# A change to a kernel

A Trainium2 kernel in raw Bass. Each change is traced through the code before it is run; then its result is given, and at the end why.

## The inputs

From the reference program:

~~~python
kernel_name = 'mk_adj_preln_d2_adj_r2_a82a8f'
~~~

The reference program's inputs, by name, type and shape:

~~~text
x: float32 [4096, 256]
adj: float32 [4096, 4096]
L0_gnn_ptr: int32 [33]
L0_gnn_Wq: float32 [256, 256]
L0_gnn_bq: float32 [256]
L0_gnn_Wk: float32 [256, 256]
L0_gnn_bk: float32 [256]
L0_gnn_Wv: float32 [256, 256]
L0_gnn_bv: float32 [256]
L1_gnn_W: float32 [256, 256]
~~~

## The kernel

This version passes the check below. Parts that the changes do not touch are left out, as marked.

~~~python
import math
import concourse.bass as bass
from concourse import mybir
from contextlib import ExitStack
from dataclasses import dataclass
F32 = mybir.dt.float32
BF16 = mybir.dt.bfloat16
F32R = mybir.dt.float32r
I32 = mybir.dt.int32
ALU = mybir.AluOpType
ACT = mybir.ActivationFunctionType
AX = mybir.AxisListType
P = 128
# ... lines 14 to 33 left out
    def tile(self, half):
        return self.m + half * self.par
def step_at(n):
    return Step(n, n // 2, n % 2, (n // 2) % 2)
def graph_layers_kernel(nc, x, adj, ptr, Wq, bq, Wk, bk, Wv, bv, W, out):
    N, D = x.shape
    T = N // P
    HT = T // 2
    KD = D // P
    CH = 512
    BPC = CH // P
    NG = N // CH
    HALF = N // 2
    HC = HALF // CH
    NPTR = ptr.shape[0]
# ... lines 49 to 56 left out
    XW = D + 2
    HALFWAY = HT // 2
# ... lines 59 to 61 left out
    HALF_SCALE = 0.5 / float(D) ** 0.5
# ... lines 63 to 68 left out
    with ctx:
        def sb(name, shape, dt=F32):
            return ctx.enter_context(nc.sbuf_tensor(name, shape, dt))
        def sem(name):
            return ctx.enter_context(nc.semaphore(name))
# ... lines 74 to 77 left out
        w1 = sb("w1", [P, KD, D])
        bqk = sb("bqk", [P, 2, KD])
        junk = sb("junk", [P, 4, D], BF16)
        ident = sb("ident", [P, P])
        ident_b = sb("ident_b", [P, P], BF16)
        ones_b = sb("ones_b", [P, P], BF16)
        graph_col = sb("graph_col", [P, T])
# ... lines 85 to 87 left out
        ptr_f = sb("ptr_f", [P, NPTR])
        in_upper = sb("in_upper", [P, NPTR])
        below_end = sb("below_end", [P, NPTR])
        borders = sb("borders", [P, HT])
        border_hit = sb("border_hit", [P, HT])
        checks = sb("checks", [P, 4])
        fast = sb("fast", [P, 1], I32)
# ... lines 95 to 102 stand in the diff
        neg_top = sb("neg_top", [P, 2, 2])
        esum = sb("esum", [P, 2, 2, 2])
        tot = sb("tot", [P, 2])
# ... lines 106 to 112 left out
        v = [sb(f"v{i}", [P, T]) for i in range(9)]
        rec = sb("rec", [P, T])
        turn = sb("turn", [P, T])
# ... lines 116 to 121 stand in the diff
                             ("adjU", N * 4), ("small", 57 * P * 4)):
            region[name] = at
            at += -(-size_b // 32) * 32
        def place(name, shape, where, offset=0, dt=F32):
            return nc.alloc_sbuf_tensor_at(name, shape, dt, offset=region[where] + offset)
        values = place("values", [P, T, XW], "values")
# ... lines 128 to 134 stand in the diff
        def place_small(name, shape, dt=F32):
            words = 1
            for n in shape[1:]:
                words *= n
            first = next(small)
            for _ in range(-(-words // P) - 1):
                next(small)
            return place(name, shape, "small", first, dt)
        probT = place_small("probT", [P, 2, BPC, P])
        xt = place_small("xt", [P, 2, 2, D])
        x1 = place_small("x1", [P, 2, 2, XW])
        cent = place_small("cent", [P, 2, D])
# ... lines 147 to 153 stand in the diff
        far_part = place_small("far_part", [P, P])
        near_part = place_small("near_part", [P, P])
        q_low = place_small("q_low", [P, KD, P])
        stage_at = next(small)
        q_hi = place("q_hi", [P, KD, P], "small", stage_at, F32R)
        q_lo = place("q_lo", [P, KD, P], "small", stage_at + KD * P * 4, F32R)
        keysU_hi = place("keysU_hi", [P, KD, HALF], "keys", 0, F32R)
        keysU_lo = place("keysU_lo", [P, KD, HALF], "keys", KD * HALF * 4, F32R)
# ... lines 162 to 169 stand in the diff
        mask_c = place("mask_c", [P, CH], "scores")
        factor_c = place("factor_c", [P, CH], "scores", CH * 4)
        near_c = place("near_c", [P, CH], "scores", 2 * CH * 4)
        product = place("product", [P, T, XW], "low")
        X_hi = place("X_hi", [P, T, XW], "qx", 0, F32R)
# ... lines 175 to 185 left out
        qx_v = qx[:, :, :].rearrange("p (g j) c -> p g j c", j=BPC)
# ... lines 187 to 195 left out
        val_v = values[:, :, :].rearrange("p (g j) d -> p g j d", j=BPC)
        graph_t = graph_row[:, :].rearrange("p (t c) -> p t c", c=P)
        adjL_t = adjL[:, :, :].rearrange("p a (t c) -> p a t c", c=P)
        adjL_q = adjL[:, :, :].rearrange("p a (s f) -> p a s f", s=QD)
        first_adj = [adjL_q[:, 0], adj_1[:, :, :], adjL_q[:, 1], adj_3[:, :, :]]
        def psum(name, banks):
# ... lines 202 to 215 stand in the diff
        s_const = sem("vector_constants_ready")
        s_wt_ps = sem("weights_turned")
        s_wt_hi = sem("turned_weights_high_ready")
        s_wt = sem("turned_weights_ready")
        s_diag = sem("diag_ready")
        s_grow_ps = sem("graph_row_in_psum")
        s_grow = sem("graph_row_copied")
        s_fast = sem("path_chosen")
        s_var = sem("variance_ready")
        s_std = sem("deviation_ready")
        s_norm = sem("normalised")
        s_hT_ps = sem("h_turned")
        s_hT_hi = sem("hT_high_ready")
# ... lines 229 to 235 stand in the diff
        s_beside = sem("adj_upper_rest_in")
        s_adjL = [sem("adj_lower_in0"), sem("adj_lower_in1")]
        s_xt = [sem("x_pair_in0"), sem("x_pair_in1")]
# ... lines 239 to 241 left out
        s_qk_used = sem("scores_read")
        s_seen = sem("waits_carried_for_reduces")
        s_sync_seen = sem("waits_carried_for_addresses")
        s_maxU = sem("upper_maximum_ready")
        s_maxL = sem("lower_maximum_ready")
        s_expB = sem("upper_rest_exp_done")
        s_expU = sem("upper_exp_done")
# ... lines 249 to 268 left out
        g_qk_used = sem("general_scores_read")
# ... lines 270 to 296 left out
        def wait(eng, s, value):
            if not isinstance(value, int) or value > 0:
                eng.wait_ge(s, value)
# ... lines 300 to 326 left out
            return 16 * (s.n // 2 + 1) if isinstance(s.n, int) else s.n * 8 - 8 * s.par + 16
        block = ctx.enter_context(nc.Block())
        @block.sync
# ... lines 330 to 344 stand in the diff
            with sp.Fori(0, (NG - 2) // 2) as i:
                x_group(2 * i + 2, 0)
                x_group(2 * i + 3, 1)
            def x_pair(s):
                wait(sp, s_x1, 2 * s.n - 2)
                sp.dma_start(xt[:, s.par], x_halves[s.tile(HALFWAY)]).then_inc(s_xt[s.par], 16)
            def x1_store(s):
                sp.wait_ge(s_csq, s.n + 1)
                sp.dma_start(x1_halves[s.tile(HALFWAY)], x1[:, s.par]).then_inc(s_x1_out[s.par], 16)
# ... lines 354 to 362 left out
            def mean_adj(t, to, arrived):
                for a in (0, 2, 1, 3):
                    sp.dma_start(to[a * RB:(a + 1) * RB], adj_q[t, a]).then_inc(arrived, 16)
            sp.wait_ge(s_fast, 1)
            flag = sp.value_load(fast[0:1, 0:1], min_val=0, max_val=1)
            with sp.If(flag > 0):
                sp.dma_start(adjU[:, HALF:N], adj_t[HT][:, HALF:N]).then_inc(s_window, 16)
                sp.dma_start(adjU[:, 0:HALF], adj_t[HT][:, 0:HALF]).then_inc(s_beside, 16)
                sp.dma_start(adjL[:, 0], adj_t[0]).then_inc(s_adjL[0], 16)
                sp.wait_ge(s_v_ps, 2 * NG)
                def step(s):
                    nxt = s.plus(1)
                    if is_step(s, HT - 1):
# ... lines 376 to 379 left out
                        sp.wait_ge(s_qk_used, (HC + 1) * (HT - 1) + HC)
                        mean_adj(1, first_adj[1], d_adj_1)
                    else:
                        wait(sp, s_expL, s.n)
                        sp.dma_start(adjL[:, nxt.par], adj_t[nxt.tile(HALFWAY)]).then_inc(s_adjL[nxt.par], 16)
                        sp.wait_ge(s_qk_used, (HC + 1) * s.n + HC)
# ... lines 386 to 404 left out
            with sp.Else():
                sp.wait_ge(s_v_ps, 2 * NG)
                def pair(s):
                    x_pair(s)
                    for slot in range(2):
                        wait(sp, s_pT_ps, (2 * s.n + slot) * NG)
                        sp.dma_start(adjL[:, 0], adj_t[s.tile(HALFWAY) + HT * slot]).then_inc(g_adj, 16)
# ... lines 412 to 433 left out
            for g in range(NG):
                if g * BPC < FIRST_BATCH:
                    sp.wait_ge(s_out_first, g + 1)
                else:
                    sp.wait_ge(s_out, g + 1 - FIRST_BATCH // BPC)
                sp.dma_start(out_g[g], res[:, g * BPC:(g + 1) * BPC, 0:D]).then_inc(s_stored, 16)
            sp.wait_ge(s_stored, 16 * NG)
        @block.gpsimd
        def _(pool):
            pool.iota(row_no_i[:, :], pattern=[[P, T]], base=0, channel_multiplier=1).then_inc(s_rows, 1)
            pool.memset(ident[:, :], 0.0).then_inc(s_ident, 1)
            pool.memset(ones_b[:, :], 1.0).then_inc(s_ident, 1)
            pool.wait_ge(s_ident, 2)
            pool.affine_select(out=ident[:, :], in_=ident[:, :], compare_op=ALU.not_equal, fill=1.0, base=0,
                               pattern=[[-1, P]], channel_multiplier=1).then_inc(s_ident, 1)
            pool.memset(rec[:, :], 1.0)
            pool.memset(turn[:, :], 0.0)
# ... lines 451 to 457 stand in the diff
                always(pool)
                pool.tensor_copy(q_hi[:, :, :].rearrange("p k c -> p (k c)"), qx[:, t, 0:D])
                pool.drain()
                pool.tensor_tensor(q_lo[:, :, :].rearrange("p k c -> p (k c)"), qx[:, t, 0:D],
                                   q_hi[:, :, :].rearrange("p k c -> p (k c)").bitcast(F32), ALU.subtract)\
# ... lines 463 to 466 left out
            def points_whole(pieces):
                pool.wait_ge(s_scale, 1)
                for m, u in pieces:
# ... lines 470 to 475 left out
                    pool.tensor_tensor(X_lo[:, t, 0:D], product[:, t, 0:D], X_hi[:, t, 0:D].bitcast(F32),
                                       ALU.subtract).then_inc(s_early, 1)
# ... lines 478 to 486 left out
            with pool.If(flag > 0):
                def stage_pair(s):
                    wait(pool, s_qk, (HC + 1) * s.n)
                    stage(s.tile(HALFWAY) + HT)
                    stage_low(s.tile(HALFWAY))
                def mask_lower(s):
# ... lines 493 to 495 left out
                    pool.tensor_scalar(same[:, s.par, :], graph_t[:, low, :], graph_col[:, bass.ds(low, 1)], None,
                                       ALU.is_equal).then_inc(s_same, 1)
                    pool.drain()
                    wait(pool, s_maxL, s.n)
# ... lines 500 to 519 left out
                    if is_step(s, HT - 1):
                        points_whole(EARLY_PIECES[-4:])
# ... lines 522 to 528 stand in the diff
                def pair(s):
                    for slot in range(2):
                        wait(pool, g_qk, NG * (2 * s.n + slot))
                        stage(s.tile(HALFWAY) + HT * slot)
                        stage_low(s.tile(HALFWAY) + HT * slot)
                steps(pool, pair)
                points_whole(EARLY_PIECES)
                mean_part()
# ... lines 537 to 557 stand in the diff
                                            ident[:, :])
                last.then_inc(s_hT_ps, 1)
            def three(dst, a, b, a_cols, b_cols, k_first=True, k_last=True):
                for n, (i, j) in enumerate(((0, 0), (0, 1), (1, 0))):
# ... lines 562 to 608 stand in the diff
                wait(pe, s_mx, taken)
                for slot in range(2):
                    for k in range(KD):
                        last = pe.transpose(bank[b][:, (slot * KD + k) * P:(slot * KD + k + 1) * P],
                                            cent[:, slot, k * P:(k + 1) * P], ident[:, :])
# ... lines 614 to 623 left out
            def mean_chunk(t, par, q, n):
                if q == 0 and after(t, 3):
                    wait(pe, d_nom, t - 1)
# ... lines 627 to 717 left out
            with pe.Else():
                pe.wait_ge(s_v, 2 * NG)
                def pair(s):
                    for slot in range(2):
                        n = 2 * s.n + slot
                        pe.wait_ge(s_q, 2 * n + 2)
                        for c in range(NG):
                            wait(pe, g_qk_used, NG * n + c - 1)
# ... lines 726 to 736 left out
                        for c in range(NG):
                            wait(pe, s_pT, NG * n + c - 1)
# ... lines 739 to 743 left out
                            if c == 0:
                                wait(pe, s_x1, n - 1)
# ... lines 746 to 759 left out
                mean_part()
        @block.scalar
# ... lines 762 to 806 stand in the diff
                act.wait_ge(s_cT_ps, s.n + 1)
                act.copy(centT[:, s.mp].rearrange("p k u (h a) c -> p h a (k u) c", a=2)[:, :, s.par],
                         bank[b][:, :].rearrange("p (h n c) -> p h n c", h=2, c=RB)).then_inc(s_cT, 1)
            def cent_squares(s):
                act.wait_ge(s_cent, 2 * s.n + 2)
                always(act)
                for slot in range(2):
                    last = act.activation(junk[:, slot], cent[:, slot], ACT.Square,
                                          accum_out=x1[:, s.par, slot, D + 1:D + 2])
                last.then_inc(s_csq, 1)
            def product_out(s, b=7, to=product_slots):
# ... lines 818 to 821 left out
                for slot in range(2):
                    act.activation(junk[:, 2 + slot], bank[b][:, slot * D:(slot + 1) * D], ACT.Square,
                                   accum_out=sq2[:, kept + slot:kept + slot + 1])
                act.copy(to[:, two, s.m, 0:D], bank[b][:, :].rearrange("p (h d) -> p h d", h=2)).then_inc(s_mx, 1)
                act.drain()
                act.copy(msq_slots[:, two, s.m], sq2[:, kept:kept + 2]).then_inc(s_msq, 1)
            done = [0]
            def asked():
                done[0] += 1
                act.wait_ge(s_f, done[0])
# ... lines 832 to 835 left out
            def product_roots(batch):
                c = BATCH_COLS[batch]
                act.wait_ge(s_msq, 2 * BATCH_END[batch])
                act.activation(quarters(roots[:, 2])[c], msq_slots[c], ACT.Sqrt).then_inc(s_fa, 1)
            def points_high(m):
                for u in range(QD):
                    t = u * PAIRS + m
                    act.activation(X_hi[:, t, 0:D], product[:, t, 0:D], ACT.Copy, scale=v[8][:, t:t + 1]).then_inc(s_hi, 1)
            def point_logs(batch):
# ... lines 845 to 847 left out
                act.activation(quarters(v[5][:, :])[c], quarters(v[3][:, :])[c], ACT.Ln, scale=-1.0,
                               bias=ones[:, 0:1]).then_inc(s_fa, 1)
# ... lines 850 to 860 left out
            def mean_part():
# ... lines 862 to 931 left out
                for fn, src, dst in FINISH_FUNCTIONS:
                    function(fn, src, dst, mean_sq, slice(FIRST_BATCH, T))
            with act.If(flag > 0):
                def exp_upper_rest(s):
                    act.wait_ge(s_maxU, s.n + 1)
                    act.activation(adjU[:, 0:HALF], adjU[:, 0:HALF], ACT.Exp, scale=2.0 * FAR,
# ... lines 938 to 944 stand in the diff
                                   bias=neg_top[:, s.par, 0:1], accum_out=esum[:, s.par, 0, 1:2]).then_inc(s_own, 1)
                def exp_lower(s):
                    act.activation(adjL[:, s.par], adjL[:, s.par], ACT.Exp, scale=2.0 * FAR,
                                   bias=neg_top[:, s.par, 0:1], accum_out=esum[:, s.par, 0, 0:1]).then_inc(s_expL, 1)
                def step(s):
                    last_step = is_step(s, HT - 1)
                    for c in range(HC + 1):
# ... lines 952 to 962 left out
                        act.wait_ge(s_pT_ps, (HC + 1) * s.n + c + 1)
                        wait(act, s_pv, (HC + 1) * s.n + c - 1)
# ... lines 965 to 1004 left out
            with act.Else():
                def pair(s):
                    for slot in range(2):
                        n = 2 * s.n + slot
                        act.wait_ge(g_max, n + 1)
                        act.activation(adjL[:, 0, :], adjL[:, 0, :], ACT.Exp, scale=2.0, bias=neg_top[:, s.par, slot:slot + 1],
                                       accum_out=esum[:, s.par, slot, 0:1]).then_inc(g_exp, 1)
                        for c in range(NG):
                            act.wait_ge(s_pT_ps, NG * n + c + 1)
                            wait(act, s_pv, NG * n + c - 1)
# ... lines 1015 to 1023 left out
                act.copy(product[:, :, 0:D], qx[:, :, 0:D]).then_inc(g_moved, 1)
# ... lines 1025 to 1031 left out
                    adj_high(n)
                act.wait_ge(s_norms[1], 16 * QD * (PAIRS - BATCH_END[0]))
                norm_roots(1)
# ... lines 1035 to 1062 stand in the diff
                dve.memset(borders[:, i:i + 1], float((i + 1) * P))
            dve.wait_ge(s_rows, 1)
# ... lines 1065 to 1132 stand in the diff
                wait(dve, s_x1_out[s.par], 16 * s.m)
                dve.scalar_tensor_tensor(out=x1[:, s.par, slot, 0:D], in0=bank[b][:, 0:D], scalar=tot[:, slot:slot + 1],
                                         in1=xt[:, s.par, slot], op0=ALU.mult, op1=ALU.add).then_inc(s_x1, 1)
            def centre(s):
# ... lines 1137 to 1144 left out
                wait(dve, s_cT_ps, s.n)
                wait(dve, s_csq, s.n)
# ... lines 1147 to 1417 left out
            with dve.If(flag > 0):
                def scores_upper(s, between=None):
                    dve.wait_ge(s_window, 16 * s.n + 16)
                    wait(dve, s_pT_ps, (HC + 1) * (s.n - 2) + HC)
                    for c in range(HC):
                        if c >= 2 and between is not None:
                            between(c)
                        dve.wait_ge(s_qk, (HC + 1) * s.n + c + 1)
                        dve.sem_inc(s_seen, 1)
                        dve.tensor_tensor_reduce(out=scores[:, s.par, c * CH:(c + 1) * CH],
                                                 in0=adjU[:, HALF + c * CH:HALF + (c + 1) * CH],
                                                 in1=bank[1 + (s.par * (HC + 1) + c) % 2][:, :], scale=1.0,
                                                 scalar=-3.0e38, op0=ALU.add, op1=ALU.max,
                                                 accum_out=mx[:, c:c + 1]).then_inc(s_qk_used, 1)
                def scores_lower(s):
# ... lines 1433 to 1451 stand in the diff
                    dve.drain()
                    wait(dve, s_pT_ps, (HC + 1) * (s.n - 1))
                    dve.sem_inc(s_seen, 1)
                    dve.tensor_tensor_reduce(out=own[:, s.par, :], in0=far_part[:, :], in1=near_part[:, :], scale=1.0,
                                             scalar=-3.0e38, op0=ALU.add, op1=ALU.max, accum_out=top[:, :])
# ... lines 1457 to 1524 left out
            with dve.Else():
                def pair(s):
                    for slot in range(2):
                        n = 2 * s.n + slot
                        dve.wait_ge(g_adj, 16 * n + 16)
                        for c in range(NG):
                            cols = slice(c * CH, (c + 1) * CH)
                            dve.tensor_scalar(mask_c[:, :], graph_row[:, cols],
                                              graph_col[:, bass.ds(s.tile(HALFWAY) + HT * slot, 1)], None, ALU.is_equal)
# ... lines 1534 to 1540 stand in the diff
                            dve.tensor_tensor_reduce(out=adjL[:, 0, cols], in0=adjL[:, 0, cols], in1=near_c[:, :], scale=1.0,
                                                     scalar=-3.0e38, op0=ALU.add, op1=ALU.max, accum_out=mx[:, c:c + 1])
                            dve.drain()
                        dve.tensor_reduce(top[:, :], mx[:, 0:NG], AX.X, ALU.max)
                        dve.drain()
                        dve.tensor_scalar(neg_top[:, s.par, slot:slot + 1], top[:, :], -2.0, None, ALU.mult).then_inc(g_max, 1)
                        dve.wait_ge(g_exp, n + 1)
                        for c in range(NG):
                            cols = slice(c * CH, (c + 1) * CH)
                            dve.tensor_scalar(mask_c[:, :], graph_row[:, cols],
                                              graph_col[:, bass.ds(s.tile(HALFWAY) + HT * slot, 1)], None, ALU.is_equal)
# ... lines 1552 to 1589 left out
~~~

## The check

Each version is built for the chip and then run in the instruction-level simulator with its race detector on. The run must end, and the outputs must be finite and agree with the reference within bounds. A version can fail by a data race, a semaphore race, a deadlock, NaN or inf, wrong values, a read of memory that it has not written, or a refusal by the build. The simulator fills memory that was never written with NaN and refuses most reads of bytes that still belong to an earlier tile.

## Change 1, to the kernel above

~~~diff
--- before.py
+++ after.py
@@ -95,8 +95,8 @@
         ln_eps = sb("ln_eps", [P, 1])
         ones = sb("ones", [P, 1])
         bnst = sb("bnst", [P, BPC, 6])
-        mv = sb("mv", [P, BPC, 2])
-        rstd = sb("rstd", [P, BPC])
+        mv = sb("mv", [P, 2, BPC, 2])
+        rstd = sb("rstd", [P, 2, BPC])
         mx = sb("mx", [P, 8])
         top = sb("top", [P, 1])
         least = sb("least", [P, 1])
@@ -116,6 +116,8 @@
         sgn = sb("sgn", [P, 2, 2])
         size = sb("size", [P, 2, 2])
         norms_in = sb("norms_in", [P, T, 2])
+        bias_q, row_w = sgn[:, 0, :], size
+        up_bias = mx[:, HC:HC + 2]
         region, at = {}, -(-nc.sbuf_base // 32) * 32
         for name, size_b in (("keys", 2 * KD * HALF * 4), ("low", HT * XW * 4), ("values", T * XW * 4), ("qx", T * XW * 4),
                              ("graph", N * 2), ("adjL", 2 * N * 4), ("scores", 2 * HALF * 4),
@@ -128,7 +130,7 @@
         qx = place("qx", [P, T, XW], "qx")
         graph_row = place("graph_row", [P, N], "graph", dt=BF16)
         xin = place("xin", [P, 2, BPC, D], "adjL", N * 4)
-        w_raw = place("w_raw", [P, 3, KD, D], "scores")
+        w_raw = place("w_raw", [P, 3, KD, D], "keys")
         counts = place("counts", [P, T, NPTR], "adjU")
         border_eq = place("border_eq", [P, HT, NPTR], "adjL")
         small = iter(range(0, 57 * P * 4, P * 4))
@@ -147,7 +149,7 @@
         centT_at = next(small)
         small = iter(range(centT_at + 2 * KD * QD * P * 4, 57 * P * 4, P * 4))
         centT = place("centT", [P, 2, KD, QD, QD, RB], "small", centT_at)
-        bv_row = place("bv_row", [P, 2, D], "small", centT_at)
+        bv_row = place("bv_row", [P, XW], "small", centT_at)
         diag = place("diag", [P, 2, CH], "small", centT_at + 2 * D * 4, BF16)
         own = place_small("own", [P, 2, P])
         same = place_small("same", [P, 2, P])
@@ -162,8 +164,8 @@
         keysL = place("keysL", [P, HT, XW], "low")
         hT_hi = place("hT_hi", [P, 2, KD, CH], "scores", 0, F32R)
         hT_lo = place("hT_lo", [P, 2, KD, CH], "scores", 2 * KD * CH * 4, F32R)
-        wT_hi = place("wT_hi", [P, 3, KD, D], "adjL", N * 4 + 2 * BPC * D * 4, F32R)
-        wT_lo = place("wT_lo", [P, 3, KD, D], "small", 0, F32R)
+        wT_hi = place("wT_hi", [P, 2, KD, XW], "adjL", N * 4 + 2 * BPC * D * 4, F32R)
+        wT_lo = place("wT_lo", [P, 2, KD, XW], "small", 0, F32R)
         adjL = place("adjL", [P, 2, N], "adjL")
         adjU = place("adjU", [P, N], "adjU")
         scores = place("scores", [P, 2, HALF], "scores")
@@ -202,14 +204,24 @@
             return ctx.enter_context(nc.psum_tensor(name, [P, banks * CH], F32))
         bank0, bank12, bank34, bank5, bank67 = (
             psum(name, n) for name, n in (("bank0", 1), ("bank12", 2), ("bank34", 2), ("bank5", 1), ("bank67", 2)))
+        value_banks = [a[:, :].rearrange("p (j c) -> p j c", j=2)[:, :, 0:XW] for a in (bank34, bank67)]
         bank = [bank0[:, :], bank12[:, 0:CH], bank12[:, CH:2 * CH], bank34[:, 0:CH], bank34[:, CH:2 * CH],
                 bank5[:, :], bank67[:, 0:CH], bank67[:, CH:2 * CH]]
         turned = [bank12[:, :], turned_1[:, :], bank34[:, :], turned_3[:, :]]
         mean_bank = [bank[5], bank[0]]
         first_mean_bank = [bank[5], bank[6], bank[7], bank[0]]
         s_ptr = sem("ptr_in")
-        s_w = sem("weights_in")
-        s_small = sem("biases_and_last_weights_in")
+        s_wqk = sem("weights_of_queries_and_keys_in")
+        s_wv = sem("weights_of_values_in")
+        s_bias = sem("biases_of_queries_and_keys_in")
+        s_bv = sem("bias_of_values_in")
+        s_w1 = sem("last_weights_in")
+        s_wide = sem("query_bias_spread")
+        s_fold_ps = sem("folded_weights_in_psum")
+        s_rest_ps = sem("folded_biases_in_psum")
+        s_col = sem("graph_numbers_ready")
+        s_rstd = sem("reciprocal_deviation_ready")
+        s_kl = sem("lower_keys_ready")
         s_xin = [sem("x_group_in0"), sem("x_group_in1")]
         s_ident = sem("ident_ready")
         s_rows = sem("row_numbers_ready")
@@ -229,7 +241,6 @@
         s_hT = sem("hT_ready")
         s_kq_ps = sem("keys_queries_in_psum")
         s_kq = sem("keys_queries_copied")
-        s_key_lo = sem("upper_keys_low_ready")
         s_v_ps = sem("values_in_psum")
         s_v = sem("values_copied")
         s_window = sem("adj_upper_window_in")
@@ -330,15 +341,15 @@
         def _(sp):
             sp.dma_start(ptr_i[:, :], ptr.rearrange("(a k) -> a k", a=1).partition_broadcast(P)).then_inc(s_ptr, 16)
             sp.dma_start(xin[:, 0], x_g[0]).then_inc(s_xin[0], 16)
-            for n, w in enumerate((Wq, Wk, Wv)):
-                sp.dma_start(w_raw[:, n], w.rearrange("(h p) d -> p h d", p=P)).then_inc(s_w, 16)
+            sp.dma_start(w_raw[:, 0], Wq.rearrange("(h p) d -> p h d", p=P)).then_inc(s_wqk, 16)
+            sp.dma_start(w_raw[:, 1], Wk.rearrange("(h p) d -> p h d", p=P)).then_inc(s_wqk, 16)
+            sp.dma_start(w_raw[:, 2], Wv.rearrange("(h p) d -> p h d", p=P)).then_inc(s_wv, 16)
             with nc.allow_non_contiguous_dma(reason="biases, one column each"):
-                sp.dma_start(bqk[:, 0], bq.rearrange("(h p) -> p h", p=P)).then_inc(s_small, 16)
-                sp.dma_start(bqk[:, 1], bk.rearrange("(h p) -> p h", p=P)).then_inc(s_small, 16)
-            for j in range(2):
-                sp.dma_start(bv_row[:, j], bv.rearrange("(a d) -> a d", a=1).partition_broadcast(P)).then_inc(s_small, 16)
-            sp.dma_start(w1[:, :, :], W.rearrange("(k p) d -> p k d", p=P)).then_inc(s_small, 16)
+                sp.dma_start(bqk[:, 0], bq.rearrange("(h p) -> p h", p=P)).then_inc(s_bias, 16)
+                sp.dma_start(bqk[:, 1], bk.rearrange("(h p) -> p h", p=P)).then_inc(s_bias, 16)
+            sp.dma_start(bv_row[:, 0:D], bv.rearrange("(a d) -> a d", a=1).partition_broadcast(P)).then_inc(s_bv, 16)
             sp.dma_start(xin[:, 1], x_g[1]).then_inc(s_xin[1], 16)
+            sp.dma_start(w1[:, :, :], W.rearrange("(k p) d -> p k d", p=P)).then_inc(s_w1, 16)
             def x_group(g, par):
                 sp.wait_ge(s_hT_ps, g - 1)
                 sp.dma_start(xin[:, par], x_g[g]).then_inc(s_xin[par], 16)
@@ -451,7 +462,30 @@
             pool.drain()
             pool.tensor_copy(X_hi[:, :, D + 1], rec[:, :])
             pool.tensor_copy(X_lo[:, :, D + 1], turn[:, :])
-            pool.wait_ge(s_kq, 2 * KD * NG // 2 + KD)
+            def normalise(g):
+                par = g % 2
+                pool.wait_ge(s_rstd, g + 1)
+                for j in range(BPC):
+                    last = pool.tensor_scalar(xin[:, par, j, :], xin[:, par, j, :], mv[:, par, j, 0:1],
+                                              rstd[:, par, j:j + 1], ALU.subtract, ALU.mult)
+                last.then_inc(s_norm, 1)
+            def diagonal(g):
+                pool.wait_ge(s_col, 1)
+                wait(pool, s_grow_ps, g - 1)
+                for j in range(BPC):
+                    t = g * BPC + j
+                    last = pool.tensor_scalar(diag[:, g % 2, j * P:(j + 1) * P], ident_b[:, :],
+                                              graph_col[:, t:t + 1], None, ALU.mult)
+                last.then_inc(s_diag, 1)
+            normalise(0)
+            normalise(1)
+            diagonal(0)
+            for g in range(NG):
+                if g < NG - 2:
+                    normalise(g + 2)
+                if g < NG - 1:
+                    diagonal(g + 1)
+            pool.wait_ge(s_kq, KD * (NG // 2 + 1))
             pool.wait_ge(s_fast, 1)
             flag = pool.value_load(fast[0:1, 0:1], min_val=0, max_val=1)
             def stage(t):
@@ -522,7 +556,7 @@
                 stage_pair(step_at(0))
                 pool.wait_ge(s_grow, NG)
                 mask_lower(step_at(0))
-                pool.wait_ge(s_kq, 2 * KD * NG)
+                pool.wait_ge(s_kq, KD * NG)
                 steps(pool, step)
                 mean_part()
             with pool.Else():
@@ -537,21 +571,41 @@
         @block.tensor
         def _(pe):
             pe.wait_ge(s_ident, 3)
-            pe.wait_ge(s_w, 16 * 3)
-            for n in range(3):
+            pe.wait_ge(s_wqk, 16 * 2)
+            for k in range(KD):
                 for h in range(KD):
-                    for k in range(KD):
-                        last = pe.transpose(bank[2 + n][:, k * D + h * P:k * D + (h + 1) * P],
-                                            w_raw[:, n, h, k * P:(k + 1) * P], ident[:, :])
-                last.then_inc(s_wt_ps, 1)
+                    last = pe.matmul(bank[2][:, k * D:(k + 1) * D], w_raw[:, 0, h, k * P:(k + 1) * P], w_raw[:, 1, h, :],
+                                     start=(h == 0), stop=(h == KD - 1))
+            last.then_inc(s_fold_ps, 1)
+            pe.wait_ge(s_wv, 16)
+            for h in range(KD):
+                for k in range(KD):
+                    last = pe.transpose(bank[3][:, k * D + h * P:k * D + (h + 1) * P],
+                                        w_raw[:, 2, h, k * P:(k + 1) * P], ident[:, :])
+            last.then_inc(s_wt_ps, 1)
+            def folded_biases():
+                pe.wait_ge(s_wide, 1)
+                for k in range(KD):
+                    for h in range(KD):
+                        pe.matmul(bank[4][:, k:k + 1], w_raw[:, 1, h, k * P:(k + 1) * P], bqk[:, 0, h:h + 1],
+                                  start=(h == 0), stop=(h == KD - 1))
+                for k in range(KD):
+                    for h in range(KD):
+                        pe.matmul(bank[4][:, KD + k:KD + k + 1], w_raw[:, 0, h, k * P:(k + 1) * P], bqk[:, 1, h:h + 1],
+                                  start=(h == 0), stop=(h == KD - 1))
+                for h, wide in enumerate((near_part, far_part)):
+                    last = pe.matmul(bank[4][:, 2 * KD:2 * KD + 1], wide[:, :], bqk[:, 1, h:h + 1], start=(h == 0),
+                                     stop=(h == KD - 1))
+                last.then_inc(s_rest_ps, 1)
             def graph_numbers(g):
                 pe.wait_ge(s_diag, g + 1)
-                pe.wait_ge(s_kq, 4 * g + 1)
+                pe.wait_ge(s_kq, KD * g + 1)
                 pe.matmul(bank[2][:, :], ones_b[:, :], diag[:, g % 2, :], start=True, stop=True)\
                   .then_inc(s_grow_ps, 1)
             def turn_h(g, par):
                 pe.wait_ge(s_norm, g + 1)
                 wait(pe, s_hT, KD * g)
+                wait(pe, s_kl, KD * min(g, NG // 2))
                 for k in range(KD):
                     for j in range(BPC):
                         last = pe.transpose(bank[k][:, j * P:(j + 1) * P], xin[:, par, j, k * P:(k + 1) * P],
@@ -562,47 +616,49 @@
                     last = pe.matmul(dst, a[i][a_cols], b[j][b_cols], start=(k_first and n == 0),
                                      stop=(k_last and n == 2))
                 return last
-            hT_parts, wT_parts = (hT_hi, hT_lo), (wT_hi, wT_lo)
+            wT_parts = (wT_hi, wT_lo)
             every = slice(None)
+            q_parts, keysU_parts = (q_hi, q_lo), (keysU_hi, keysU_lo)
             def project(g, par):
+                gu = g - NG // 2
+                if gu < 0:
+                    parts, h_cols = (hT_hi, hT_lo), lambda k, a, b: (every, par, k, slice(a, b))
+                else:
+                    parts, h_cols = keysU_parts, lambda k, a, b: (every, k, slice(gu * CH + a, gu * CH + b))
                 pe.wait_ge(s_hT, KD * (g + 1))
-                for w in range(2):
-                    for h in range(KD):
-                        i = w * KD + h
-                        wait(pe, s_kq, 4 * g + i - 3)
-                        if i == 0:
-                            wait(pe, s_grow, g)
-                        if w == 1 and g > NG // 2:
-                            pe.wait_ge(s_key_lo, KD * (g - NG // 2 - 1) + h + 1)
-                        for k in range(KD):
-                            last = three(bank[2 + i][:, :], wT_parts, hT_parts,
-                                         (every, w, k, slice(h * P, (h + 1) * P)), (every, par, k, every),
-                                         k == 0, k == KD - 1)
-                        last.then_inc(s_kq_ps, 1)
-                if g < NG - 1:
-                    turn_h(g + 1, 1 - par)
+                for h in range(KD):
+                    wait(pe, s_kq, KD * (g - 1) + h + 1)
+                    if h == 0:
+                        pe.wait_ge(s_wt, 1)
+                        wait(pe, s_grow, g)
+                    for k in range(KD):
+                        last = three(bank[(2, 5)[h]][:, :], wT_parts, parts, (every, 0, k, slice(h * P, (h + 1) * P)),
+                                     h_cols(k, 0, CH), k == 0, k == KD - 1)
+                    last.then_inc(s_kq_ps, 1)
+                    if h == 0 and g < NG - 1:
+                        turn_h(g + 1, 1 - par)
+                pe.wait_ge(s_wt, 3)
                 for b in range(2):
                     if b == 1:
                         graph_numbers(g)
                     wait(pe, s_v, 2 * g + b - 1)
                     for j in range(2):
                         for k in range(KD):
-                            last = three(bank[6 + b][:, j * D:(j + 1) * D], hT_parts, wT_parts,
-                                         (every, par, k, slice((2 * b + j) * P, (2 * b + j + 1) * P)),
-                                         (every, 2, k, every), k == 0, k == KD - 1)
+                            last = three(value_banks[b][:, j, :], parts, wT_parts,
+                                         h_cols(k, (2 * b + j) * P, (2 * b + j + 1) * P),
+                                         (every, 1, k, every), k == 0, k == KD - 1)
                     last.then_inc(s_v_ps, 1)
             turn_h(0, 0)
-            pe.wait_ge(s_wt, 3)
+            folded_biases()
             for g in range(NG - 1):
                 project(g, g % 2)
             pe.wait_ge(s_fast, 1)
             flag = pe.value_load(fast[0:1, 0:1], min_val=0, max_val=1)
             project(NG - 1, (NG - 1) % 2)
             pe.wait_ge(s_grow, NG)
-            pe.wait_ge(s_kq, 4 * NG)
-            pe.wait_ge(s_key_lo, KD * NG // 2)
-            pe.wait_ge(s_small, 16 * 5)
-            q_parts, keysU_parts = (q_hi, q_lo), (keysU_hi, keysU_lo)
+            pe.wait_ge(s_kq, KD * NG)
+            pe.wait_ge(s_kl, KD * NG // 2)
+            pe.wait_ge(s_w1, 16)
             def turn_cent(s, taken, b=7):
                 pe.wait_ge(s_cent, 2 * s.n + 2)
                 wait(pe, s_cT, s.n)
@@ -762,45 +818,44 @@
         def _(act):
             def deviation(g):
                 act.wait_ge(s_var, g + 1)
-                act.activation(rstd[:, :], mv[:, :, 1], ACT.Sqrt, bias=ln_eps[:, 0:1]).then_inc(s_std, 1)
+                act.activation(rstd[:, g % 2], mv[:, g % 2, :, 1], ACT.Sqrt, bias=ln_eps[:, 0:1]).then_inc(s_std, 1)
             def relu_h(g, par):
                 act.wait_ge(s_hT_ps, g + 1)
-                wait(act, s_v_ps, 2 * g - 2)
+                gu = g - NG // 2
+                if gu < 0:
+                    wait(act, s_v_ps, 2 * g - 2)
                 for k in range(KD):
-                    act.activation(hT_hi[:, par, k, :], bank[k][:, :], ACT.Relu).then_inc(s_hT_hi, 1)
-            def keys_queries(g):
-                for w in range(2):
-                    for h in range(KD):
-                        act.wait_ge(s_kq_ps, 4 * g + w * KD + h + 1)
-                        src = bank[2 + w * KD + h][:, :]
-                        gu = g - NG // 2
-                        if w == 0:
-                            ins = act.activation(qx_v[:, g, :, h * P:(h + 1) * P],
-                                                 src.rearrange("p (j c) -> p j c", j=BPC), ACT.Identity,
-                                                 bias=bqk[:, 0, h:h + 1], scale=HALF_SCALE)
-                        elif gu < 0:
-                            ins = act.activation(keysL[:, g * BPC:(g + 1) * BPC, h * P:(h + 1) * P],
-                                                 src.rearrange("p (j c) -> p j c", j=BPC), ACT.Identity,
-                                                 bias=bqk[:, 1, h:h + 1])
-                        else:
-                            ins = act.activation(keysU_hi[:, h, gu * CH:(gu + 1) * CH], src, ACT.Identity,
-                                                 bias=bqk[:, 1, h:h + 1])
-                        ins.then_inc(s_kq, 1)
+                    to = hT_hi[:, par, k, :] if gu < 0 else keysU_hi[:, k, gu * CH:(gu + 1) * CH]
+                    act.activation(to, bank[k][:, :], ACT.Relu).then_inc(s_hT_hi, 1)
+            def keys_lower(g):
+                for k in range(KD):
+                    act.wait_ge(s_hT, KD * g + k + 1)
+                    act.activation(keysL[:, g * BPC:(g + 1) * BPC, k * P:(k + 1) * P],
+                                   bank[k][:, :].rearrange("p (j c) -> p j c", j=BPC), ACT.Relu).then_inc(s_kl, 1)
+            def queries(g, h):
+                act.wait_ge(s_kq_ps, KD * g + h + 1)
+                act.activation(qx_v[:, g, :, h * P:(h + 1) * P], bank[(2, 5)[h]][:, :].rearrange("p (j c) -> p j c", j=BPC),
+                               ACT.Identity, bias=bias_q[:, h:h + 1], scale=HALF_SCALE).then_inc(s_kq, 1)
             def project(g, par):
-                if 0 < g < NG - 1:
-                    deviation(g + 1)
-                keys_queries(g)
+                queries(g, 0)
                 if g < NG - 1:
                     relu_h(g + 1, 1 - par)
+                if g < NG - 2:
+                    deviation(g + 2)
+                queries(g, 1)
+                if g + 1 < NG // 2:
+                    keys_lower(g + 1)
                 act.wait_ge(s_grow_ps, g + 1)
                 act.copy(graph_row[:, g * CH:(g + 1) * CH], bank[2][:, :]).then_inc(s_grow, 1)
             deviation(0)
-            for n in range(3):
-                act.wait_ge(s_wt_ps, n + 1)
-                act.copy(wT_hi[:, n].rearrange("p k d -> p (k d)"), bank[2 + n][:, :]).then_inc(s_wt_hi, 1)
+            act.wait_ge(s_fold_ps, 1)
+            act.copy(wT_hi[:, 0, :, 0:D], bank[2][:, :].rearrange("p (k d) -> p k d", k=KD)).then_inc(s_wt_hi, 1)
             relu_h(0, 0)
+            deviation(1)
+            act.wait_ge(s_wt_ps, 1)
+            act.copy(wT_hi[:, 1, :, 0:D], bank[3][:, :].rearrange("p (k d) -> p k d", k=KD)).then_inc(s_wt_hi, 1)
+            keys_lower(0)
             act.wait_ge(s_const, 1)
-            deviation(1)
             for g in range(NG):
                 project(g, g % 2)
             def cent_copy(s, b=7):
@@ -938,7 +993,7 @@
                                    bias=neg_top[:, s.par, 1:2], accum_out=esum[:, s.par, 1, 0:1]).then_inc(s_expB, 1)
                 def exp_upper(s):
                     act.activation(scores[:, s.par, :], scores[:, s.par, :], ACT.Exp, scale=2.0,
-                                   bias=neg_top[:, s.par, 1:2], accum_out=esum[:, s.par, 1, 1:2]).then_inc(s_expU, 1)
+                                   bias=up_bias[:, s.par:s.par + 1], accum_out=esum[:, s.par, 1, 1:2]).then_inc(s_expU, 1)
                 def exp_own(s):
                     act.wait_ge(s_maxL, s.n + 1)
                     act.activation(own[:, s.par, :], own[:, s.par, :], ACT.Exp, scale=2.0,
@@ -1035,28 +1090,48 @@
                 mean_part()
         @block.vector
         def _(dve):
-            def statistics(g, par):
+            def statistics(g):
+                par = g % 2
                 dve.wait_ge(s_xin[par], 16 * (g // 2 + 1))
                 for j in range(BPC):
                     dve.bn_stats(bnst[:, j, :], xin[:, par, j, :])
+                wait(dve, s_norm, g - 1)
                 dve.drain()
                 for j in range(BPC):
-                    last = dve.bn_aggr(mv[:, j, :], bnst[:, j, :])
+                    last = dve.bn_aggr(mv[:, par, j, :], bnst[:, j, :])
                 last.then_inc(s_var, 1)
-            def normalise(g, par):
+            def inverse(g):
                 dve.wait_ge(s_std, g + 1)
-                dve.reciprocal(rstd[:, :], rstd[:, :])
-                dve.drain()
-                for j in range(BPC):
-                    last = dve.tensor_scalar(xin[:, par, j, :], xin[:, par, j, :], mv[:, j, 0:1], rstd[:, j:j + 1],
-                                             ALU.subtract, ALU.mult)
-                last.then_inc(s_norm, 1)
+                dve.reciprocal(rstd[:, g % 2], rstd[:, g % 2]).then_inc(s_rstd, 1)
             def low_h(g, par):
+                gu = g - NG // 2
                 for k in range(KD):
                     dve.wait_ge(s_hT_hi, KD * g + k + 1)
-                    dve.scalar_tensor_tensor(out=hT_lo[:, par, k, :], in0=bank[k][:, :], scalar=0.0,
-                                             in1=hT_hi[:, par, k, :].bitcast(F32), op0=ALU.max,
+                    if gu < 0:
+                        to, hi = hT_lo[:, par, k, :], hT_hi[:, par, k, :]
+                    else:
+                        to, hi = keysU_lo[:, k, gu * CH:(gu + 1) * CH], keysU_hi[:, k, gu * CH:(gu + 1) * CH]
+                    dve.scalar_tensor_tensor(out=to, in0=bank[k][:, :], scalar=0.0, in1=hi.bitcast(F32), op0=ALU.max,
                                              op1=ALU.subtract).then_inc(s_hT, 1)
+            def weights_low(n):
+                dve.wait_ge(s_wt_hi, n + 1)
+                dve.tensor_tensor(wT_lo[:, n, :, 0:D], bank[2 + n][:, :].rearrange("p (k d) -> p k d", k=KD),
+                                  wT_hi[:, n, :, 0:D].bitcast(F32), ALU.subtract).then_inc(s_wt, 1)
+            def graph_borders():
+                dve.tensor_tensor(border_eq[:, :, :], borders[:, :].unsqueeze(2).to_broadcast([P, HT, NPTR]),
+                                  ptr_f[:, :].unsqueeze(1).to_broadcast([P, HT, NPTR]), ALU.is_equal)
+                dve.tensor_scalar(in_upper[:, :], ptr_f[:, :], float(HALF), None, ALU.is_gt)
+                dve.tensor_scalar(below_end[:, :], ptr_f[:, :], float(N), None, ALU.is_lt)
+                dve.drain()
+                dve.tensor_reduce(border_hit[:, :], border_eq[:, :, :], AX.X, ALU.max)
+                dve.tensor_tensor(in_upper[:, :], in_upper[:, :], below_end[:, :], ALU.mult)
+                dve.drain()
+                dve.tensor_reduce(checks[:, 0:1], border_hit[:, :], AX.X, ALU.add)
+                dve.tensor_reduce(checks[:, 1:2], in_upper[:, :], AX.X, ALU.add)
+                dve.drain()
+                dve.tensor_tensor(checks[:, 2:3], checks[:, 0:1], checks[:, 1:2], ALU.subtract)
+                dve.drain()
+                dve.tensor_scalar(fast[:, :], checks[:, 2:3], float(HT), None, ALU.is_ge).then_inc(s_fast, 1)
             dve.memset(ln_eps[:, :], LN_EPS)
             dve.memset(ones[:, :], 1.0)
             for i in range(HT):
@@ -1065,68 +1140,51 @@
             dve.tensor_copy(row_no[:, :], row_no_i[:, :])
             dve.wait_ge(s_ident, 3)
             dve.tensor_copy(ident_b[:, :], ident[:, :])
-            dve.drain()
-            statistics(0, 0)
-            normalise(0, 0)
-            for n in range(3):
-                dve.wait_ge(s_wt_hi, n + 1)
-                dve.tensor_tensor(wT_lo[:, n].rearrange("p k d -> p (k d)"), bank[2 + n][:, :],
-                                  wT_hi[:, n].rearrange("p k d -> p (k d)").bitcast(F32), ALU.subtract)\
-                   .then_inc(s_wt, 1)
-            low_h(0, 0)
-            dve.wait_ge(s_small, 16 * 5)
-            dve.tensor_scalar(bqk[:, 0], bqk[:, 0], HALF_SCALE, None, ALU.mult).then_inc(s_const, 1)
-            statistics(1, 1)
-            normalise(1, 1)
             dve.wait_ge(s_ptr, 16)
             dve.tensor_copy(ptr_f[:, :], ptr_i[:, :])
             dve.drain()
             dve.tensor_tensor(counts[:, :, :], row_no[:, :].unsqueeze(2).to_broadcast([P, T, NPTR]),
                               ptr_f[:, :].unsqueeze(1).to_broadcast([P, T, NPTR]), ALU.is_ge)
+            statistics(0)
+            inverse(0)
+            dve.tensor_reduce(graph_col[:, :], counts[:, :, :], AX.X, ALU.add).then_inc(s_col, 1)
+            dve.wait_ge(s_bias, 16 * 2)
+            for h, wide in enumerate((near_part, far_part)):
+                last = dve.tensor_scalar(wide[:, :], ones_b[:, :], bqk[:, 0, h:h + 1], None, ALU.mult)
+            last.then_inc(s_wide, 1)
+            weights_low(0)
+            statistics(1)
+            low_h(0, 0)
+            inverse(1)
+            dve.wait_ge(s_rest_ps, 1)
+            dve.tensor_scalar(bias_q[:, :], bank[4][:, 0:KD], HALF_SCALE, None, ALU.mult).then_inc(s_const, 1)
+            dve.tensor_scalar(row_w[:, :, :], bank[4][:, KD:2 * KD].unsqueeze(2).to_broadcast([P, KD, 2]), HALF_SCALE, None,
+                              ALU.mult)
+            dve.tensor_scalar(bv_row[:, D:XW], bank[4][:, 2 * KD:2 * KD + 1].to_broadcast([P, 2]), HALF_SCALE, None, ALU.mult)
+            weights_low(1)
             dve.drain()
-            dve.tensor_reduce(graph_col[:, :], counts[:, :, :], AX.X, ALU.add)
-            dve.tensor_tensor(border_eq[:, :, :], borders[:, :].unsqueeze(2).to_broadcast([P, HT, NPTR]),
-                              ptr_f[:, :].unsqueeze(1).to_broadcast([P, HT, NPTR]), ALU.is_equal)
-            dve.tensor_scalar(in_upper[:, :], ptr_f[:, :], float(HALF), None, ALU.is_gt)
-            dve.tensor_scalar(below_end[:, :], ptr_f[:, :], float(N), None, ALU.is_lt)
+            dve.tensor_copy(wT_hi[:, 1, :, D:XW], row_w[:, :, :])
             dve.drain()
-            dve.tensor_reduce(border_hit[:, :], border_eq[:, :, :], AX.X, ALU.max)
-            dve.tensor_tensor(in_upper[:, :], in_upper[:, :], below_end[:, :], ALU.mult)
-            dve.drain()
-            dve.tensor_reduce(checks[:, 0:1], border_hit[:, :], AX.X, ALU.add)
-            dve.tensor_reduce(checks[:, 1:2], in_upper[:, :], AX.X, ALU.add)
-            dve.drain()
-            dve.tensor_tensor(checks[:, 2:3], checks[:, 0:1], checks[:, 1:2], ALU.subtract)
-            dve.drain()
-            dve.tensor_scalar(fast[:, :], checks[:, 2:3], float(HT), None, ALU.is_ge).then_inc(s_fast, 1)
-            def diagonal(g):
-                wait(dve, s_grow_ps, g - 1)
-                for j in range(BPC):
-                    t = g * BPC + j
-                    last = dve.tensor_scalar(diag[:, g % 2, j * P:(j + 1) * P], ident_b[:, :],
-                                             graph_col[:, t:t + 1], None, ALU.mult)
-                last.then_inc(s_diag, 1)
+            dve.tensor_tensor(wT_lo[:, 1, :, D:XW], row_w[:, :, :], wT_hi[:, 1, :, D:XW].bitcast(F32), ALU.subtract)\
+               .then_inc(s_wt, 1)
+            dve.wait_ge(s_bv, 16)
             def project(g, par):
-                diagonal(g)
-                if 0 < g < NG - 1:
-                    statistics(g + 1, 1 - par)
-                    normalise(g + 1, 1 - par)
-                gu = g - NG // 2
-                if gu >= 0:
-                    for h in range(KD):
-                        dve.wait_ge(s_kq, 4 * g + KD + h + 1)
-                        dve.scalar_tensor_tensor(out=keysU_lo[:, h, gu * CH:(gu + 1) * CH], in0=bank[2 + KD + h][:, :],
-                                                 scalar=bqk[:, 1, h:h + 1],
-                                                 in1=keysU_hi[:, h, gu * CH:(gu + 1) * CH].bitcast(F32),
-                                                 op0=ALU.add, op1=ALU.subtract).then_inc(s_key_lo, 1)
+                if g < NG - 2:
+                    statistics(g + 2)
                 if g < NG - 1:
                     low_h(g + 1, 1 - par)
+                if g < NG - 2:
+                    inverse(g + 2)
                 for b in range(2):
                     dve.wait_ge(s_v_ps, 2 * g + b + 1)
-                    dve.tensor_tensor(val_v[:, g, 2 * b:2 * b + 2, 0:D], bank[6 + b][:, :].rearrange("p (j d) -> p j d", j=2),
-                                      bv_row[:, :, :], ALU.add).then_inc(s_v, 1)
+                    dve.tensor_tensor(val_v[:, g, 2 * b:2 * b + 2, :], value_banks[b],
+                                      bv_row[:, :].unsqueeze(1).to_broadcast([P, 2, XW]), ALU.add).then_inc(s_v, 1)
+                if g == 1:
+                    graph_borders()
             for g in range(NG):
                 project(g, g % 2)
+            def row_part(t):
+                return values[:, bass.ds(t, 1), D]
             def attend(groups, s, slot, b):
                 dve.wait_ge(s_pv, groups)
                 dve.wait_ge(s_xt[s.par], turns(s))
@@ -1433,19 +1491,25 @@
                     dve.drain()
                     dve.wait_ge(s_same, s.n + 1)
                     dve.wait_ge(s_qk, (HC + 1) * s.n + HC + 1)
-                    dve.tensor_tensor(near_part[:, :], same[:, s.par, :], bank[1 + (s.par * (HC + 1) + HC) % 2][:, 0:P],
-                                      ALU.mult).then_inc(s_qk_used, 1)
-                def maximum(par, slot, done):
+                    dve.scalar_tensor_tensor(out=near_part[:, :], in0=bank[1 + (s.par * (HC + 1) + HC) % 2][:, 0:P],
+                                             scalar=row_part(s.tile(HALFWAY)), in1=same[:, s.par, :], op0=ALU.add,
+                                             op1=ALU.mult).then_inc(s_qk_used, 1)
+                def maximum(par, slot, done, row=None):
                     dve.drain()
                     dve.scalar_tensor_tensor(out=top[:, :], in0=least[:, :], scalar=FAR, in1=top[:, :],
                                              op0=ALU.mult, op1=ALU.max)
                     dve.drain()
+                    if row is not None:
+                        dve.tensor_scalar(up_bias[:, par:par + 1], top[:, :], row, -2.0, ALU.subtract, ALU.mult)
                     dve.tensor_scalar(neg_top[:, par, slot:slot + 1], top[:, :], -2.0, None, ALU.mult).then_inc(done, 1)
                 def maximum_upper(s):
                     dve.wait_ge(s_beside, 16 * s.n + 16)
                     dve.tensor_reduce(least[:, :], adjU[:, 0:HALF], AX.X, ALU.min)
                     dve.tensor_reduce(top[:, :], mx[:, 0:HC], AX.X, ALU.max)
-                    maximum(s.par, 1, s_maxU)
+                    row = row_part(s.tile(HALFWAY) + HT)
+                    dve.drain()
+                    dve.tensor_scalar(top[:, :], top[:, :], row, None, ALU.add)
+                    maximum(s.par, 1, s_maxU, row)
                 def maximum_lower(s):
                     dve.wait_ge(s_adjL[s.par], turns(s))
                     dve.wait_ge(s_pushed, s.n + 1)
@@ -1534,7 +1598,9 @@
                             dve.drain()
                             dve.tensor_scalar(factor_c[:, :], mask_c[:, :], 1.0 - FAR, FAR, ALU.mult, ALU.add)
                             dve.wait_ge(g_qk, NG * n + c + 1)
-                            dve.tensor_tensor(near_c[:, :], mask_c[:, :], bank[1 + c % 2][:, :], ALU.mult).then_inc(g_qk_used, 1)
+                            dve.scalar_tensor_tensor(out=near_c[:, :], in0=bank[1 + c % 2][:, :],
+                                                     scalar=row_part(s.tile(HALFWAY) + HT * slot), in1=mask_c[:, :],
+                                                     op0=ALU.add, op1=ALU.mult).then_inc(g_qk_used, 1)
                             dve.drain()
                             dve.tensor_tensor(adjL[:, 0, cols], adjL[:, 0, cols], factor_c[:, :], ALU.mult)
                             dve.drain()
~~~

### Trace

1. Hunks in diff order.
   - `mv` and `rstd` gain a parity axis.
   - `bias_q`, `row_w` and `up_bias` are views of `sgn`, `size` and `mx`.
   - `w_raw` moves from "scores" to "keys"; `bv_row` becomes `[P, XW]`; `wT_hi` and `wT_lo` become `[P, 2, KD, XW]`.
   - `value_banks` puts values in banks 3,4 and 6,7. The load semaphores are split, five others are added, and `s_key_lo` goes.
   - SP: new load order. Pool: takes over `normalise` and `diagonal`; `s_kq` counts change.
   - PE: folds Wq and Wk, adds `folded_biases`, and rewrites `project`.
   - ACT: `keys_lower` and `queries`. DVE: `inverse`, `weights_low`, `graph_borders`, and values XW wide.
   - Score code adds `row_part`; `exp_upper` uses `up_bias`.

2. Algebra. With `w_raw[p,n,h,:]` holding row h*P+p, bank 2 receives Wq^T·Wk. PE's `project` uses it as the stationary operand, so qx is scale·(Wk^T·Wq·h + Wk^T·bq), and the keys become h itself. `folded_biases` puts Wk^T·bq in columns 0,1, Wq^T·bk in columns 2,3 and bq·bk in column 4, where `wide` repeats bq along the free axis. The missing term h·Wq^T·bk + bq·bk is constant per query row and lands in `values[:, t, D]`. Could dropping it from softmax matter? The near score is masked, so yes, and `near_part`/`near_c` form (qk+row)*mask. For the upper window `up_bias` = -2(top-row), so exp(2·score+2·row-2·top) results, with top raised by row before the FAR comparison. The algebra agrees.

3. Space. Taking D=256 and N=4096: `w_raw` is 6144 of 32768 bytes in "keys". `wT_hi` ends at 16384+8192+4128=28704 of 32768. `wT_lo` covers small 0..4128, under `probT` and the first 32 bytes of `xt`; the `xt` load follows `s_v_ps` 2*NG. `bv_row` ends at 1032, below `diag` at 2048. `near_part` and `far_part` lie beyond `centT`, clear of these. The growth in `mv` and `rstd` is at most 48 bytes before padding; the total cannot be formed from printed lines. `up_bias` takes columns 4,5 of 8 in `mx`, and the fast path's printed uses take 0:HC.

4. `w_raw` against `keysU_hi`: the first `relu_h` with gu=0 waits `s_hT_ps` 5, an increment PE makes after `folded_biases`. The last weight reads are therefore ordered before that overwrite.

5. Prologue, as a cycle hunt. DVE `statistics(0)` gives `s_var` 1; ACT `deviation(0)` gives `s_std` 1; DVE `inverse(0)` gives `s_rstd` 1; Pool `normalise(0)` gives `s_norm` 1; PE `turn_h(0)` follows the fold and V transposes. ACT copies bank 2, then `relu_h(0)`, then `deviation(1)`, which needs `s_var` 2; DVE makes that before `low_h(0)`. `inverse(1)` then proceeds. PE `folded_biases` needs `s_wide`, made before `weights_low(0)`. ACT's second copy precedes `keys_lower(0)` and `s_const`; DVE `weights_low(1)` meets `s_wt_hi` 2. No cycle.

6. Loop at g=2 of 8. DVE `statistics(4)` needs x group 4, whose load waits `s_hT_ps` 3, already made in `project(1)`; it also waits `s_norm` 3, so `mv[0]` is free after `normalise(2)`. PE turns group 3 after `s_norm` 4, from `inverse(3)` in DVE's g=1 trip. ACT `relu_h(3)`, then `deviation(4)`; DVE `low_h(3)`, `inverse(4)`; Pool `normalise(4)`, then `diagonal(3)` waiting `s_grow_ps` 2. PE `graph_numbers(2)` needs `s_diag` 3, from Pool's previous trip. All predecessors are earlier. At g=7 the `g < NG - 1` and `g < NG - 2` guards drop the next-group work.

7. Banks 0,1. ACT reads bank k, DVE waits `s_hT_hi`, then ACT `keys_lower` waits `s_hT`: the two never share a bank. PE rewrites after `s_hT` KD*g and `s_kl` KD*min(g,4); for `turn_h(1)` that is 2 and 2, from `keys_lower(0)`. From group 4 on, the cap 8 equals all lower increments.

8. Banks 2,5. `queries` for g waits for `s_kq` 2(g-1)+h+1, and bank 2 also for `s_grow` g; `graph_numbers(g)` waits `s_kq` 2g+1. Each prior reader is counted. The first write of bank 2 waits `s_wt` 1, after DVE's `weights_low(0)`.

9. Banks 3,4 at first values: could DVE still be reading bias columns or V weights? PE waits `s_wt` 3, whose last increment follows all those reads and the D:XW columns of both halves, with drains between dependent steps. Later trips wait `s_v` 2g+b-1, exactly the previous use of that pair. Each 258-column output stays in one 2 KiB bank, as the Trainium skill's PSUM page requires. The `start=` groups in bank 4 run one after another, so the bank-wide clearing of has_written bits described there cuts no open group.

10. After the projections, do fast-path writes reuse 3,4 without `s_v`? PE's fast body is left out. The printed scores use banks 1,2; probability turning follows ACT exps gated by `s_maxU`, made by DVE after its last value read. The general path waits `s_v` 2*NG explicitly.

11. hT and keysU reuse. `relu_h(g+1)` waits `s_v_ps` 2g while lower, covering group g-1's readers; upper groups have separate slices. PE waits `s_hT` for both high and low parts, so removing `s_key_lo` leaves no unguarded read.

12. Early `graph_borders` at g=1: `border_eq` lies in the first half of adjL, away from `xin`. `s_fast` follows it and `counts`' earlier reduction, so the adjacency loads cannot reach live bytes. `graph_col` is reduced after the drain in `statistics(0)` and reaches Pool by `s_col`.

13. New operands: Pool touches only SBUF. `row_part` gives a `[P,1]` fp32 scalar, and every new VectorE instruction has at most one PSUM tensor. `values[:, :, D]` is written by the widened val_v add; a drain precedes its first use in `maximum_upper` or `near_part`. `exp_upper` reads `up_bias` after `exp_upper_rest` waited `s_maxU`, incremented after the `up_bias` write, parity-buffered like `neg_top`. `bias_q` sits in `sgn`; the later writers of `sgn` are not printed.

14. Forecast: no failing step was met. The riskiest new access is the value matmul into banks 3,4, closed by `pe.wait_ge(s_wt, 3)`. Residual doubt is with unseen users of `sgn`, `size` and PE's fast body. The version is expected to pass.

Verdict before the run: it passes the check (chance of passing: 78 in 100).

### Result

The version read memory that it had not written, or went out of bounds.

~~~text
RuntimeError: Attempt to read data for sbuf tensor X_lo_85 (id: 91) accessed memory that's potentially conflicting with
  - values_49 (line 128, 
~~~

## Why change 1 failed

Another version passed the same check. Against the failing version:

~~~diff
--- before.py
+++ after.py
@@ -1177,8 +1177,8 @@
                     inverse(g + 2)
                 for b in range(2):
                     dve.wait_ge(s_v_ps, 2 * g + b + 1)
-                    dve.tensor_tensor(val_v[:, g, 2 * b:2 * b + 2, :], value_banks[b],
-                                      bv_row[:, :].unsqueeze(1).to_broadcast([P, 2, XW]), ALU.add).then_inc(s_v, 1)
+                    dve.tensor_tensor(val_v[:, g, 2 * b:2 * b + 2, 0:D + 1], value_banks[b][:, :, 0:D + 1],
+                                      bv_row[:, 0:D + 1].unsqueeze(1).to_broadcast([P, 2, D + 1]), ALU.add).then_inc(s_v, 1)
                 if g == 1:
                     graph_borders()
             for g in range(NG):
~~~

In the prologue Pool writes constants into the last column: `pool.tensor_copy(X_lo[:, :, D + 1], turn[:, :])`, with `turn` zeroed, and `X_hi`'s from `rec`, set to 1.0. Later printed `X_lo` writes cover `0:D`, so column D+1 must survive the projections.

The message says that a read of `X_lo` met bytes that conflict with `values`. `values` has rows of XW = D+2 words, and `X_lo` is likewise indexed up to column D+1. The passing kernel wrote `val_v[:, g, 2 * b:2 * b + 2, 0:D]`, which protected the constant. The change writes `val_v[:, g, 2 * b:2 * b + 2, :]`: columns D and D+1 both get the row term, since `row_w` is broadcast to two columns. Column D+1 then belongs to `values`, and a later `X_lo` read of it is refused. The reading instruction is not printed; that it reads column D+1 is likely, supported by the repair.

The repair's `0:D + 1` keeps column D, which `row_part` needs, and spares D+1. That is a cure.

The deciding rule is the check's, and the message reports a case of it: most reads of bytes that still belong to another tensor are refused. A chip would likely be harmed too (not run): if the columns line up, the zero becomes a scaled query-key bias term, wrong unless that term vanishes.

The trace in hindsight. Step 13 noted the widened val_v add only as the producer of `values[:, :, D]`; step 9 looked only at the D:XW columns of the weights, and what it says of them holds. Neither asked what else lived in column D+1 of `values`. The prologue's `pool.tensor_copy(X_lo[:, :, D + 1], turn[:, :])` stood as context in the Pool hunk, and no step visited it.

`place("X_hi", [P, T, XW], "qx", 0, F32R)` shows the scheme: a later tensor over an XW-pitched buffer whose early writers stop at D. `values` and `keysL` had the same tail, which their printed early writers left alone. `X_lo`'s own `place` line is not printed, but a constant set this early must sit where `0:D` writers spare it, and `product` at "low", of T rows, already runs into "values". That made `values[..., D + 1]` a live byte to check before the write was widened.

Step 3's space arithmetic checked moved buffers but not the newly written columns. Step 14 was false with it: the new access at fault was the widened write of `values`, not the value matmul into banks 3,4, and its residual doubt did not name `X_lo`. Two slips had no part in the failure: step 1 counts five added semaphores besides the split load ones where the diff adds six, and step 8 gives `queries` the `s_kq` wait that PE's `project` makes.

To carry over. When a change widens a write into padding columns of a placed buffer, list every tensor laid over that region and look for constants stored in those columns beforehand. Tensors with the same row pitch and early one-column writes are the sign.
